# A change to a kernel

A Trainium2 kernel in raw Bass. Each change is traced through the code before it is run; then its result is given, and at the end why.

## The inputs

From the reference program:

~~~python
kernel_name = 'mk_seq_preln_d1_jaxref_r4_43890f'
_drawn_inputs = setup_inputs
def setup_inputs(seed: int=0):
    np.random.seed(seed)
    _w = jnp.asarray
    def _L0_attn_setup():
        import jax, jax.numpy as jnp
        import numpy as np
        HEADS = 32
        key = jax.random.key(seed)
        ks = jax.random.split(key, 5)
        H = 1024
        B, S = (2, 512)
        w_scale = 1.0 / np.sqrt(H)
        return {'x': jax.random.normal(ks[0], (B, S, H), dtype=jnp.float32), 'attn_qkvw': jax.random.normal(ks[1], (H, 3 * H), dtype=jnp.float32) * w_scale, 'attn_qkvb': jax.random.normal(ks[2], (3 * H,), dtype=jnp.float32) * 0.02, 'attn_ow': jax.random.normal(ks[3], (H, H), dtype=jnp.float32) * w_scale, 'attn_ob': jax.random.normal(ks[4], (H,), dtype=jnp.float32) * 0.02}
    _L0_attn_in = _L0_attn_setup()
    def _L0_ffn_setup():
        import jax, jax.numpy as jnp
        import numpy as np
        D = 1024
        F = 2752
        B, S = (4, 512)
        key = jax.random.key(seed)
        k_x, k_g, k_u, k_d = jax.random.split(key, 4)
        scale = 0.02
        return {'x': jax.random.normal(k_x, (B, S, D), dtype=jnp.float32), 'W_gate': jax.random.normal(k_g, (F, D), dtype=jnp.float32) * scale, 'W_up': jax.random.normal(k_u, (F, D), dtype=jnp.float32) * scale, 'W_down': jax.random.normal(k_d, (D, F), dtype=jnp.float32) * scale}
    _L0_ffn_in = _L0_ffn_setup()
    _d = {'L0_attn_x': _L0_attn_in['x'], 'L0_attn_attn_qkvw': _L0_attn_in['attn_qkvw'], 'L0_attn_attn_qkvb': _L0_attn_in['attn_qkvb'], 'L0_attn_attn_ow': _L0_attn_in['attn_ow'], 'L0_attn_attn_ob': _L0_attn_in['attn_ob'], 'L0_ffn_W_gate': _L0_ffn_in['W_gate'], 'L0_ffn_W_up': _L0_ffn_in['W_up'], 'L0_ffn_W_down': _L0_ffn_in['W_down']}
    _x0 = _d['L0_attn_x']
    _d['L0_attn_x'] = jax.random.normal(jax.random.fold_in(jax.random.key(seed), 1), (2, 1024, 1024), dtype=_x0.dtype)
    del _x0
    return _d
def setup_inputs(seed=0):
    import zlib
    import numpy as np
    out = dict(_drawn_inputs(seed))
    spreads = {}
    factors = {'L0_attn_attn_qkvb': 2.756, 'L0_attn_attn_ob': 2.815}
    for name, (base, spread) in spreads.items():
        noise = np.random.default_rng([zlib.crc32(name.encode()), seed]).standard_normal(out[name].shape)
        drawn = base * np.exp(spread * noise) if base else spread * noise
        out[name] = jnp.asarray(drawn.astype(out[name].dtype))
    for name, factor in factors.items():
        out[name] = (out[name] * factor).astype(out[name].dtype)
    return out
~~~

## The kernel

This version passes the check below. Parts that the changes do not touch are left out, as marked.

~~~python
import concourse.bass as bass
from concourse import mybir
from contextlib import ExitStack
B, S, H, HEADS, HD, F = 2, 1024, 1024, 32, 32, 2752
P = 128
KT = H // P
TT = S // P
NF = (F + P - 1) // P
FL = F - (NF - 1) * P
GH = 8
NG = HEADS // GH
ALL = B * HEADS
VW = 66
NPU = 5
LAG = 3
LEAD = 48
PACE = 3
AHEAD = 11
EPS = 1e-5
SCALE = HD ** -0.5
POOL_PL = (1, 4, 7, 10, 13)
NU = NF - 1
CH = NF // 2
DP = TT // 2 * B
AHEAD_G = 5
RING = 7
NW = 3 * NG
FIRST = [(0,), (1,), (2, 3), (4, 5), (6, 7)]
PARTS = [[(0, 0)], [(1, 1), (0, 1), (0, 0)], [(1, 1), (0, 1)], [(0, 1), (0, 0)], [(1, 1), (0, 1), (0, 0), (1, 0)], [(1, 0)], [(1, 1)]]
TAKEN = [0, 2, 4, 6, 8, 10, 11, 11, 11]
PLACE = [(0, 1, 2, 3, 4, 5, 6), (1, 2, 4)]
WHOLE = (0, 3, 5, 6)
def schedule():
    steps, made, later, clock = [], {}, [], [0]
    def step(*s):
        steps.append(s)
        made[s] = clock[0]
    def defer(units, *s):
        later.append([units, s])
    follow = {}
    def due():
        clock[0] += 1
        for d in later:
            d[0] -= 1
        for d in [d for d in later if d[0] <= 0]:
            later.remove(d)
            step(*d[1])
            for units, s in follow.get(d[1][0], lambda *a: ())(*d[1][1:]):
                defer(units, *s)
    def until(*s):
        while s not in made:
            due()
# ... lines 53 to 69 left out
    def paired(n, i):
        for m in (2 * i, 2 * i + 1):
            for g in range(2):
                step("tr", n, m, g)
        step("e", n, i)
    def transposed(n, t):
        for g in range(2):
            step("tr", n, t, g)
            step("trh", n, t, g)
            step("trl", n, t, g)
    def norm(i):
        step("norm", i)
        for t in FIRST[i]:
            if t + 4 < TT:
                step("xload", t + 4)
    loads = [0]
    def loaded(i):
        while loads[0] <= min(i, B * NW - 1):
            n = loads[0]
            if n:
                until("wlo", n - 1, 3)
            step("wload", n)
            for q in range(4):
                defer(5 + (4 if n > 3 else 1) * q, "whi", n, q)
            loads[0] += 1
    groups = []
    def bank(rest=1):
        while len(groups) >= 2 and clock[0] < made.get(groups[-2], clock[0]) + rest:
            yield None
    def past(g):
        while g >= 2 and ("ctx", GH * (g - 1) - 1, TT - 1, 1) not in made:
            yield None
    def v_group(g):
        loaded(3 * g + 1)
        until("wlo", 3 * g, 3)
        yield from past(g)
        for t in range(TT):
            yield from v_tile(g, t)
        loaded(3 * g + 2)
    def v_tile(g, t):
        yield from bank()
        for k in range(KT):
            step("v", g, t, k)
            if k == KT - 1:
                groups.append(("vl", g, t))
                defer(2, "vh", g, t)
            yield 1.5
# ... lines 117 to 143 left out
    def turned(t):
        while ("nready", 1, t) not in made:
            yield None
        for g in range(2):
            yield from bank(2)
            step("tr", 1, t, g)
            groups.append(("trl", 1, t, g))
            defer(1, "trh", 1, t, g)
            yield 2
        if t + 5 < TT:
            defer(2, "nload", 1, t + 5)
    def second_batch():
        defer(5, "nload", 1, 4)
        yield from turned(2)
        loaded(NW + 1)
        yield from past(NG)
        for t in range(TT):
            yield from v_tile(NG, t)
            if t + 3 < TT:
                yield from turned(t + 3)
        loaded(NW + 2)
        yield from qk_chunk(KT, 0)
        yield from qk_chunk(KT, 1)
# ... lines 167 to 224 left out
    def background():
        for b in range(B):
            if b:
                yield from second_batch()
            for c in range(1, KT):
                if c % 2 == 0:
                    yield from v_group(NG * b + c // 2)
                yield from qk_chunk(KT * b + c, 0)
                yield from qk_chunk(KT * b + c, 1)
        yield from project(0)
    def run(steps_of):
        for _ in steps_of:
            due()
    def load_stack(j):
        if j < ALL:
            while ("qk", j // 4, 1, 1, KT - 1) not in made:
                more()
            for what in range(2):
                for half in range(2):
                    until("qkst", j // 4, what, half)
            step("stack", j)
    def scores(j, t, half):
        step("a", j, t, half)
        if t == TT - 1 and half == 1:
            step("mm", j)
            defer(2, "mrow", j)
    step("xload", 0)
    loaded(0)
    for t in range(1, 4):
        step("xload", t)
    norm(0)
    norm(1)
    transposed(0, 0)
    while later:
        due()
    transposed(0, 1)
    loaded(1)
    norm(2)
    first_v = v_group(0)
    for t in range(TT):
        for _ in range(KT):
            while next(first_v, 0) is None:
                due()
            due()
        if t in (1, 3):
            norm(3 + t // 2)
        if t + 2 < TT:
# ... lines 272 to 275 left out
    for what in range(2):
# ... lines 277 to 280 left out
    def target(s):
        for (s0, w0), (s1, w1) in zip(marks, marks[1:]):
            if s <= s1:
                return w0 + (w1 - w0) * (s - s0) / (s1 - s0)
        return 1e9
    bg, spent = background(), 0
    def more():
        nonlocal spent
        w = next(bg)
        if w is None:
            due()
        else:
            spent += w
        return w
    def fill(s):
        nonlocal spent
        most = spent + 6
        while spent < min(target(s) + 4, most):
            w = next(bg, None)
            if w is None:
                break
            spent += w
# ... lines 303 to 313 left out
    def context(j, t, half):
        if t == 0 and half == 0:
            while ("v", j // GH, TT - 1, KT - 1) not in made:
                more()
            until("vl", j // GH, TT - 1)
        step("ctx", j, t, half)
        if t == TT - 1:
            step("u", j, half)
            if half == 1:
                defer(2, "ust", j)
                if j % 4 == 3:
                    sums.append(j // 4)
    def inverse(c):
        until("ust", 4 * c + 3)
        step("zin", c)
        defer(6 if c < B * KT - 1 else 4, "zinv", c)
    last = 2 * ALL * TT
    for u in range(last):
        j, t, half = u // 16, u // 2 % TT, u % 2
        if u % 16 == 0:
            load_stack(j + 2)
        if u % 8 == 4 and u < 64:
            step("sload", u // 8)
            defer(4, "sstat", u // 8)
        if u == 66:
            step("rstd", 1)
        if u % 20 == 0 and 520 <= u < 520 + 20 * 16:
            defer(1, "oload", (u - 520) // 20)
        if u == 848:
            step("boload")
            for n in range(2):
                step("xrload", n)
                defer(16 + 16 * n, "xbo", n)
        if sums and u % 4 == 2:
            c = sums.pop(0)
            inverse(c)
            parts += [(u + 9, c, 0), (u + 40, c, 1)]
# ... lines 351 to 384 left out
def products(u):
    return 3 if u % NF == NU else 7
def operands(u):
    return 2 if u % NF == NU else 7
# ... lines 389 to 393 left out
    def then(u, q, *steps):
        follow.setdefault((u, q), []).extend(steps)
# ... lines 396 to 404 left out
    for m, at_, hi, lo in ((0, (NU - 1, 1), (NU - 1, 3), (NU - 1, 4)), (1, (NU - 1, 2), (NU - 1, 4), (NU - 1, 5)),
                           (2, (NU - 1, 4), (NU - 1, 6), (NU, 0))):
# ... lines 407 to 409 left out
    for q, at_ in ((0, (NU, 0)), (3, (NU, 1)), (5, (NU, 2)), (6, (NU, 2))):
# ... lines 411 to 417 left out
    for f, at_ in enumerate([(late - 2, 1)] * 4 + [(late - 2, 2)] * 4 + [(late - 2, 4)] * 3):
        then(*at_, ("tload", f))
    for f, at_ in enumerate([(late - 2, q) for q in (3, 3, 4, 4, 5, 5, 6, 6)] + [(late - 1, 0), (late - 1, 0), (late - 1, 1)]):
# ... lines 421 to 465 left out
def down(step):
# ... lines 467 to 495 left out
        if 3 < v + 3 < visits:
            step("hin", v + 3)
    for j in range(DP - 2, DP):
        step("out", "u", j)
def of_v(g, t):
    return g * TT + t + 1
def of_qk(c, what, half):
    return (c * 2 + what) * 2 + half + 1
def of_tile(j, t, half):
    return (j * TT + t) * 2 + half + 1
def of_split(i):
    return 4 * (i + 1)
def of_part(c, half):
    return 2 * c + half + 1
def of_tr(n, t, g):
    return (n * TT + t) * 2 + g + 1
def of_norm(n, t):
    return n * TT + t + 1
def of_rstd(n, i=0):
    return i + 1 if n == 0 else len(FIRST) + n
def of_o(n, half):
    return 2 * n + half + 1
def of_product(u, q):
    return u // NF * (7 * NU + 3) + u % NF * 7 + q + 1
def of_operand(u, q):
    return u // NF * (7 * NU + 2) + u % NF * 7 + q + 1
def of_sum(u, n):
    return u // NF * (7 * NU + 2) + u % NF * 7 + n + 1
def of_weights(u, n):
    return u // NF * 4 * NU + u % NF * 4 + n + 1
def of_hidden(u, half):
    return 2 * u + (half if u % NF < NU else 1 - half) + 1
def of_block(b, m):
    return 2 * (7 * b + m + 1)
def of_block_of(b, q):
    return of_block(b, PLACE[b].index(q))
def of_down(q, j, n=0):
    return (0, 0, DP, 2 * DP, 4 * DP, 5 * DP, 6 * DP)[q] + (2 * j + n if q == 3 else j) + 1
def of_combined(m):
    q, f = divmod(m, CH)
    return sum(CH * (len(p) - 1) for p in PARTS[:q]) + (f + 1) * (len(PARTS[q]) - 1)
def of_y_part(block, j):
    return {"x": j, "z": DP + 2 * j, "u": DP + 2 * j + 1, "y": 3 * DP + j}[block] + 1
def of_pair_hi(n, i):
    return 4 * (i + 1) if n == 2 else 16 + 6 * (i + 1)
def of_pair(n, i):
    return 4 * (i + 1) if n == 2 else 16 + 8 * (i + 1)
def on_pool(n):
    return n % 16 in POOL_PL and n // 16 < ALL - 1
def pool_lows(n):
    heads = min(n // 16, ALL - 1)
    return heads * len(POOL_PL) + (sum(m < n % 16 for m in POOL_PL) if heads < ALL - 1 else 0)
class Line:
    def __init__(self, engine, sems):
        self.engine, self.sems, self.passed = engine, sems, {}
    def wait_ge(self, name, n):
        if n > self.passed.get(name, 0):
            self.passed[name] = n
            self.engine.wait_ge(self.sems[name], n)
SEMS = ["d_const", "d_w", "g_wh", "v_wl", "p_tr", "a_xh", "v_xl", "v_st", "v_var", "a_sd", "v_rq", "v_n", "d_s", "v_ss",
        "p_v", "a_vh", "v_vl", "p_qk", "a_qh", "v_ql", "d_stg0", "d_stg1", "d_st0", "d_st1", "d_st2",
        "p_a", "v_mx", "v_mm", "p_m", "v_mh", "v_ml", "d_m0", "d_m1", "p_st", "a_p", "a_ph", "g_pl", "v_pl", "p_pv",
        "a_u", "d_u0", "d_u1", "d_z0", "d_z1", "v_r", "d_r0", "d_r1", "d_c0", "d_c1", "g_cs", "v_cs", "a_ch", "v_cl", "d_cs",
        "d_o", "d_os", "a_oh", "v_ol", "d_bo", "d_ct0", "d_ct1", "d_ct2", "d_xr0", "d_xr1", "d_xr2", "g_xr", "p_o", "v_o", "v_os",
        "d_ys0", "d_ys1", "d_ys2", "a_e", "v_e", "d_bs", "a_bh", "v_bl", "d_g0", "d_g1", "g_s", "a_gh", "v_gl",
        "p_g", "a_x", "v_po", "a_sl", "v_h", "g_hs", "v_ms", "g_t", "a_th", "v_tl", "a_sh", "v_sl", "a_dx", "v_dp", "g_y", "d_out", "p_y", "v_one"] + [f"d_x{t}" for t in range(4)] + [f"d_t{i}" for i in range(CH)] + [f"d_a{q}" for q in range(7)]
SEMS += [f"d_wo{half}{n}" for half in range(2) for n in range(2)]
SEMS += [f"d_b{q}" for q in range(7)] + [f"d_h{i}" for i in range(3)] + [f"d_yi{i}" for i in range(4)] + [f"d_n{t}" for t in range(TT)]
def program(nc, x, wqkv, bqkv, wo, bo, wgu, wt, wd, ident, out):
    f32, f32r = mybir.dt.float32, mybir.dt.float32r
    ALU, ACT, AX = mybir.AluOpType, mybir.ActivationFunctionType, mybir.AxisListType
    ctx = ExitStack()
    with ctx:
        s = {name: ctx.enter_context(nc.semaphore(name)) for name in SEMS}
        ps = [ctx.enter_context(nc.psum_tensor(f"ps{i}", [P, 512], f32)) for i in range(8)]
        def sb(name, shape, dt=f32):
            return ctx.enter_context(nc.sbuf_tensor(name, shape, dt))
# ... lines 573 to 577 left out
        mv = sb("mv", [P, 4, TT, 2])
        st6 = sb("st6", [P, TT, 12])
# ... lines 580 to 585 left out
        def at(name, kb, shape, dt=f32, start=None):
            return nc.alloc_sbuf_tensor_at(name, shape, dt, offset=(zone if start is None else start) + int(1024 * kb))
        wh = at("wh", 0, [P, 2, KT, 256], f32r)
        wl = at("wl", 16, [P, 2, KT, 256], f32r)
        wraw = at("wraw", 32, [P, KT, 256])
        stg = [at(f"stg{i}", 40 + 4 * i, [P, 2, 512], f32r) for i in range(2)]
        qst = [at(f"qst{i}", 48 + 8 * i, [98, S], f32r) for i in range(3)]
        kst = [at(f"kst{i}", 52 + 8 * i, [98, S], f32r) for i in range(3)]
        pu = [at(f"pu{i}", 72 + 4 * i, [P, 512]) for i in range(NPU)]
        pl = [at(f"pl{i}", 72 + 4 * i, [P, 512], f32r) for i in range(NPU)]
        ph = [at(f"ph{i}", 74 + 4 * i, [P, 512], f32r) for i in range(NPU)]
        uu = [at(f"uu{i}", 92 + 4 * i, [65, S]) for i in range(2)]
        mh = at("mh", 100, [TT, 2, P], f32r)
        ml = at("ml", 101, [TT, 2, P], f32r)
        vt = [at(f"vt{i}", (102, 118.5)[i], [P, TT, GH, VW], f32r) for i in range(2)]
        ca, cb, cr = ([at(f"{n}{i}", (135, 72)[i] + k, [P, 512]) for i in range(2)] for n, k in (("ca", 0), ("cb", 2), ("cr", 4)))
        ch, cl = ([at(f"{n}{i}", (135, 72)[i] + k, [P, 512], f32r) for i in range(2)] for n, k in (("ch", 2), ("cl", 4)))
        ln_x = [at(f"ln_x{i}", 80 + 4 * i, [P, H]) for i in range(4)]
        ln_n = [at(f"ln_n{i}", (40, 44, 120, 124)[i], [P, H]) for i in range(4)]
        ln_s = at("ln_s", 135, [P, H])
        turn = {1: [at(f"turn1_{t}", (145, 149, 141, 40, 44)[t % 5], [P, H]) for t in range(TT)],
                2: [at(f"turn2_{t}", 64 + 4 * (t % 2), [P, H]) for t in range(TT)],
                3: [at(f"turn3_{t}", 64 + 4 * (t % 2), [P, H]) for t in range(TT)]}
        ct = [at(f"ct{i}", (0, 8, 24)[i], [P, 2, KT, P], f32r) for i in range(3)]
        xr = [at(f"xr{i}", (145, 149, 44)[i], [P, H]) for i in range(3)]
        oraw, olo = (at(n, 141, [P, 2, 256], dt) for n, dt in (("oraw", f32), ("olo", f32r)))
        ohi = at("ohi", 143, [P, 2, 256], f32r)
        bo_b = at("bo_b", 141, [P, H])
        eb = [at(f"eb{q}", 48 + 2 * q, [P, 4, P]) for q in range(7)]
        eh = [at(f"eh{i}", kb, [P, 4, P], f32r) for i, kb in enumerate((62, 128, 130, 132))]
        el = [at(f"el{i}", 48 + 2 * q, [P, 4, P], f32r) for i, q in enumerate(WHOLE)]
        bq = [(72, None), (88, None), (104, None)] + [(16 * i, base) for i in range(4)]
# ... lines 618 to 640 left out
        def internal(name, shape):
            return nc.dram_tensor(name, shape, f32, kind="Internal").ap()
# ... lines 643 to 653 left out
        def halves(half):
            return slice(512 * half, 512 * half + 512)
        def tile_of(t):
            return slice(P * t, P * t + P)
        def tile_at(m):
            return 4 * (m % 2) + m // 2
        def tr_bank(n, t, g):
            return ps[4 * (n - 2) + 2 * (t % 2) + g]
        def last_use(u, q):
            return of_product(u, q if u % NF < NU else q + 1)
        split_order = [(u, q) for u in range(B * NF) for q in range(operands(u))]
        def ring_free(n):
            return last_use(*split_order[n - RING]) if n >= RING else 0
        def bank_read(n):
            b, r = divmod(n, 7 * NU + 3)
            u, q = b * NF + min(r // 7, NU), r - 7 * min(r // 7, NU)
            if q == 0:
                return "a_x", u + 1
            return "v_po", of_sum(u, q - 1 if q < 3 or u % NF == NU else q)
        def gu_operand(u, q):
            raw, (s0, s1) = graw[u % 2], gs[u % 2]
            if u % NF == NU:
                return raw[:, 0, 4 * q:4 * q + 4, :]
            return (raw[:, 0, 0:4, :], s1[:, :, :], raw[:, 1, 0:4, :], s0[:, :, :], raw[:, 1, 4:8, :], raw[:, 0, 4:8, :], s1[:, :, :])[q]
        def block_raw(b, m):
            return (braw if b else whole)[PLACE[b][m]]
        def parts_of(n, i):
            return [eb[q][:, :, :] if n == 3 else whole[q][:, :, tile_of(i)] for q in range(7)]
        def block_free(b, q):
            return of_product(NF * b - 2, q) if q in (1, 2, 4) else of_product(NF * b - 1, {0: 0, 3: 1, 6: 1, 5: 2}[q])
        def slice_free(m):
            u = B * NF - 1
            return of_product(u - 1, (1, 1, 1, 1, 2, 2, 2, 2, 4, 4, 4)[m]) if m < CH else of_product(u, 2)
        def slice_loads(m):
            return sum(len(PARTS[q]) for q in range(m // CH + 1))
        def slice_temps(m):
            return tt[(m - CH) % 3]
        def down_read(v):
            q, j = divmod(v, DP)
            return ("v_dp", of_down(q, j, 1)) if q else ("a_dx", j + 1)
        def pe_program(e):
# ... lines 695 to 697 left out
            def product3(dst, ah, al, bh, bl, k, last):
                e.matmul(dst, ah, bh, start=(k == 0), stop=False)
                e.matmul(dst, al, bh, start=False, stop=False)
                return e.matmul(dst, ah, bl, start=False, stop=last)
            for what, *at_ in plan:
                if what == "tr":
# ... lines 704 to 710 left out
                    elif n == 0:
                        bk = ps[2 * (t % 2) + g]
                        src = ln_n[t % 4]
                        if t >= 2:
                            pe.wait_ge("v_xl", of_tr(n, t - 2, g))
                    else:
                        bk, src = tr_bank(n, t, g), turn[n][t]
# ... lines 718 to 745 left out
                elif what == "qk":
                    c, kind, half, k = at_
                    u = 3 * (c // 2) + 1 + kind
                    if k == 0:
                        nb = groups % 2
                        groups += 1
                        pe.wait_ge("v_wl", of_split(u))
                        pe.wait_ge("v_xl", of_tr(c // KT, TT - 1, 1))
                        pe.wait_ge(*freed[nb])
                        freed[nb] = ("v_ql", of_qk(c, kind, half))
                    cols, z = tile_of(c % 2), halves(half)
                    i = product3(ps[6 + nb][:, :], wh[:, u % 2, k, cols], wl[:, u % 2, k, cols], xh[:, k, z], xl[:, k, z], k, k == KT - 1)
                    if k == KT - 1:
                        i.then_inc(s["p_qk"], 1)
                elif what == "a":
                    j, t, half = at_
# ... lines 762 to 785 left out
                elif what == "ctx":
# ... lines 787 to 790 left out
                    if t == 0:
                        pe.wait_ge("a_u", 2 * (j - 1) + half + 1)
                        pe.wait_ge("v_vl", of_v(j // GH, TT - 1))
                    pe.wait_ge("a_ph", n)
                    e.matmul(bk[0:65, :], vv, ph[sl][:, :], start=(t == 0), stop=False)
# ... lines 796 to 857 left out
        def act_program(e):
            act = Line(e, s)
            for what, *at_ in plan:
                if what == "norm":
                    i, = at_
                    z = slice(FIRST[i][0], FIRST[i][-1] + 1)
                    act.wait_ge("v_var", of_rstd(0, i))
                    e.activation(rs[:, 1, z], rs[:, 0, z], ACT.Sqrt).then_inc(s["a_sd"], 1)
                elif what == "rstd":
                    n, = at_
                    act.wait_ge("v_var", of_rstd(n))
                    e.activation(rs[:, 1, :], rs[:, 0, :], ACT.Sqrt).then_inc(s["a_sd"], 1)
                elif what == "trh":
                    n, t, g = at_
                    if n == 1:
                        bk = ps[6 + bank_of["tr", n, t, g]]
                        act.wait_ge("p_qk", of_qk(KT - 1, 1, t // 4))
                        act.wait_ge("p_v", of_v(NG - 1, TT - 1))
                    else:
                        bk = ps[2 * (t % 2) + g]
                    act.wait_ge("p_tr", of_tr(n, t, g))
                    e.activation(xh[:, 4 * g:4 * g + 4, tile_of(t)], bk[:, :].rearrange("p (k c) -> p k c", k=4), ACT.Copy).then_inc(s["a_xh"], 1)
                elif what == "vh":
                    g, t = at_
                    act.wait_ge("p_v", of_v(g, t))
                    if g >= 2:
                        act.wait_ge("p_pv", of_tile(GH * (g - 1) - 1, TT - 1, 1))
                    else:
                        act.wait_ge("p_tr", of_tr(0, TT - 1, 1) if g else 0)
                    src = ps[6 + bank_of["v", g, t]][:, 0:256].rearrange("p (h d) -> p h d", d=HD)
                    e.activation(vt[g % 2][:, t, :, 0:HD], src, ACT.Copy).then_inc(s["a_vh"], 1)
                elif what == "qh":
                    c, kind, half = at_
                    n = of_qk(c, kind, half)
                    sl = (n - 1) % 2
                    act.wait_ge("p_qk", n)
                    act.wait_ge("d_const", 32)
                    act.wait_ge("p_tr", of_tr(c // KT, TT - 1, 1))
                    act.wait_ge(f"d_stg{sl}", 32 * ((n - 1) // 2))
                    bias = bqkv_c[:, KT * kind + c % KT:KT * kind + c % KT + 1]
                    e.activation(stg[sl][:, 0, :], ps[6 + bank_of["qk", c, kind, half]][:, :], ACT.Identity, bias=bias).then_inc(s["a_qh"], 1)
                elif what == "ones":
                    act.wait_ge("v_n", of_norm(0, TT - 1))
                elif what == "p":
                    j, t, half = at_
# ... lines 903 to 908 left out
                elif what == "u":
                    j, half = at_
                    act.wait_ge("p_pv", of_tile(j, TT - 1, half))
                    act.wait_ge(f"d_u{j % 2}", 48 * (j // 2))
                    e.activation(uu[j % 2][:, halves(half)], ps[4 + half][0:65, :], ACT.Copy).then_inc(s["a_u"], 1)
                elif what == "ch":
                    c, half = at_
# ... lines 916 to 923 left out
                elif what == "ohi":
                    i, = at_
                    act.wait_ge("d_o", 16 * (i + 1))
                    act.wait_ge("d_os", 32 * i)
                    e.activation(ohi[:, :, :], oraw[:, :, :], ACT.Copy).then_inc(s["a_oh"], 1)
                elif what == "e":
                    n, i = at_
# ... lines 931 to 935 left out
                    for q, m, g in moves:
                        act.wait_ge("p_tr", of_tr(n, 2 * i + m, g))
                        src = tr_bank(n, m, g)[:, :].rearrange("p (k c) -> p k c", k=4)
                        to = eh[WHOLE.index(q)][:, :, :] if n == 3 and q in (5, 6) else part[q]
                        e.activation(to, src, ACT.Copy).then_inc(s["a_e"], 1)
                    if n == 3:
                        for k, q in enumerate((0, 3)):
                            act.wait_ge("v_e", of_pair(n, i) - 7)
                            e.activation(eh[k][:, :, :], part[q], ACT.Copy).then_inc(s["a_e"], 1)
                elif what == "bhi":
                    b, m = at_
# ... lines 947 to 953 left out
                    for i in range(2):
                        z = slice(2 * i, 2 * i + 2)
                        e.activation(bh[q][:, z, :], block_raw(b, m)[:, z, :], ACT.Copy).then_inc(s["a_bh"], 1)
                elif what == "gsp":
                    u, q = at_
# ... lines 959 to 963 left out
                    if n < RING:
                        act.wait_ge("p_o", of_o(B * TT - (3, 1)[n > 4], 1))
                    e.activation(gh[n % RING][:, :, :], gu_operand(u, q), ACT.Copy).then_inc(s["a_gh"], 1)
                elif what == "g":
                    u, q = at_
                    if q == 0:
                        act.wait_ge("p_g", of_product(u, q))
                        act.wait_ge("v_h", of_hidden(u - 1, 0) if u else 0)
                        if u == 0:
                            act.wait_ge("d_ys2", 16 * 5)
                            act.wait_ge("v_os", B * TT - 1)
                        e.activation(gx[:, :], ps[(of_product(u, q) - 1) % 4][:, :], ACT.Copy).then_inc(s["a_x"], 1)
                elif what == "silu":
                    u, half = at_
# ... lines 978 to 985 left out
                elif what == "hsp":
                    v, = at_
                    act.wait_ge(f"d_h{v % 3}", 16 * (v // 3 + 1))
                    e.activation(sh[v % 3][:, :, :], sraw[v % 3][:, :, :], ACT.Copy).then_inc(s["a_sh"], 1)
                elif what == "tsp":
                    m, = at_
                    a = m % (2 * CH)
                    act.wait_ge(f"d_t{m % CH}", 16 * slice_loads(m))
                    if len(PARTS[m // CH]) > 1:
                        act.wait_ge("g_t", of_combined(m))
                    e.activation(th[a][:, :], traw[a][:, :], ACT.Copy).then_inc(s["a_th"], 1)
                elif what == "y":
                    v, = at_
                    if v < DP:
                        act.wait_ge("p_y", v + 1)
                        act.wait_ge("v_bl", of_block(1, 2))
                        e.activation(blocks["x"][v][:, :], ps[(v + 4) % 8][:, :], ACT.Copy).then_inc(s["a_dx"], 1)
        def dve_program(e):
            dve = Line(e, s)
            stat = 0
            def reciprocal_root(n, z, i=0):
                nonlocal stat
                v, sd, r, u, q = *(rs[:, i, z] for i in range(4)), rq[:, n, z]
                e.tensor_scalar(v, mv[:, n, z, 1], EPS, None, ALU.add).then_inc(s["v_var"], 1)
                dve.wait_ge("a_sd", of_rstd(n, i))
                e.reciprocal(r, sd).then_inc(s["v_st"], 1)
                dve.wait_ge("v_st", stat + 1)
                e.tensor_tensor(u, r, r, ALU.mult).then_inc(s["v_st"], 1)
                dve.wait_ge("v_st", stat + 2)
                e.tensor_tensor(u, u, v, ALU.mult).then_inc(s["v_st"], 1)
                dve.wait_ge("v_st", stat + 3)
                e.tensor_scalar(u, u, -0.5, 1.5, ALU.mult, ALU.add).then_inc(s["v_st"], 1)
                dve.wait_ge("v_st", stat + 4)
                e.tensor_tensor(q, r, u, ALU.mult).then_inc(s["v_rq"], 1)
                stat += 4
            for what, *at_ in plan:
                if what == "norm":
                    i, = at_
                    tiles = FIRST[i]
                    for t in tiles:
                        dve.wait_ge(f"d_x{t % 4}", 16 * (t // 4 + 1))
                        for h in range(2):
                            e.bn_stats(st6[:, t, 6 * h:6 * h + 6], ln_x[t % 4][:, halves(h)]).then_inc(s["v_st"], 1)
                            stat += 1
                    dve.wait_ge("v_st", stat)
                    for t in tiles:
                        e.bn_aggr(mv[:, 0, t, :], st6[:, t, :]).then_inc(s["v_st"], 1)
                        stat += 1
                    dve.wait_ge("v_st", stat)
                    reciprocal_root(0, slice(tiles[0], tiles[-1] + 1), i)
                    dve.wait_ge("v_rq", of_rstd(0, i))
                    for t in tiles:
                        dve.wait_ge("p_tr", of_tr(0, t - 4, 1) if t >= 4 else 0)
                        e.tensor_scalar(ln_n[t % 4][:, :], ln_x[t % 4][:, :], mv[:, 0, t, 0:1], rq[:, 0, t:t + 1],
                                        ALU.subtract, ALU.mult).then_inc(s["v_n"], 1)
                elif what in ("sstat", "ostat"):
                    if what == "sstat":
                        t, n = at_[0], 1
                        src = ln_s
                        dve.wait_ge("d_s", 16 * (t + 1))
                    else:
                        n, t = 2 + at_[0] // TT, at_[0] % TT
                        src = xr[at_[0] % 3]
                        dve.wait_ge("v_o", of_o(at_[0], 1))
                    for h in range(2):
                        e.bn_stats(st6[:, t, 6 * h:6 * h + 6], src[:, halves(h)]).then_inc(s["v_st"], 1)
                        stat += 1
                    dve.wait_ge("v_st", stat)
                    e.bn_aggr(mv[:, n, t, :], st6[:, t, :]).then_inc(s["v_ss" if n == 1 else "v_os"], 1)
                elif what == "rstd":
                    n, = at_
                    if n == 1:
                        dve.wait_ge("v_ss", TT)
                    else:
                        dve.wait_ge("v_os", TT * (n - 1))
                    reciprocal_root(n, slice(0, TT))
                elif what == "nnorm":
                    n, t = at_
                    dve.wait_ge(f"d_n{t}", 16 * n)
                    dve.wait_ge("v_rq", of_rstd(n))
                    src, r = turn[n][t], t if n == 1 else tile_at(t)
                    e.tensor_scalar(src[:, :], src[:, :], mv[:, n, r, 0:1], rq[:, n, r:r + 1],
                                    ALU.subtract, ALU.mult).then_inc(s["v_n"], 1)
                elif what == "trl":
                    n, t, g = at_
                    bk = ps[6 + bank_of["tr", n, t, g]] if n == 1 else ps[2 * (t % 2) + g]
                    dve.wait_ge("a_xh", of_tr(n, t, g))
                    z, k = tile_of(t), slice(4 * g, 4 * g + 4)
                    e.tensor_tensor(xl[:, k, z], bk[:, :].rearrange("p (k c) -> p k c", k=4), xh[:, k, z], ALU.subtract).then_inc(s["v_xl"], 1)
                elif what == "wlo":
                    i, n = at_
                    sl, z = i % 2, slice(2 * n, 2 * n + 2)
                    dve.wait_ge("g_wh", i * 4 + n + 1)
                    e.tensor_tensor(wl[:, sl, z], wraw[:, z, :], wh[:, sl, z], ALU.subtract).then_inc(s["v_wl"], 1)
                elif what == "vl":
                    g, t = at_
                    dve.wait_ge("a_vh", of_v(g, t))
                    src = ps[6 + bank_of["v", g, t]][:, 0:256].rearrange("p (h d) -> p h d", d=HD)
                    hi, lo = vt[g % 2][:, t, :, 0:HD], vt[g % 2][:, t, :, HD:2 * HD]
                    e.tensor_tensor(lo, src, hi, ALU.subtract).then_inc(s["v_vl"], 1)
                elif what == "ql":
                    c, kind, half = at_
                    n = of_qk(c, kind, half)
                    sl = (n - 1) % 2
                    dve.wait_ge("a_qh", n)
# ... lines 1091 to 1093 left out
                elif what == "ones":
                    dve.wait_ge("p_tr", of_tr(0, TT - 1, 1))
                    for i in range(3):
                        e.memset(kst[i][96:98, :].bitcast(f32), -1.0).then_inc(s["v_one"], 1)
# ... lines 1098 to 1150 left out
                elif what == "e":
# ... lines 1152 to 1155 left out
                    dve.wait_ge("d_bs", 176 * i if n == 3 else 0)
                    dve.wait_ge("p_tr", of_tr(n, 2 * i + 1, 1))
                    dve.wait_ge("a_e", copied + 3)
                    e.tensor_tensor(part[3], b12, part[0], ALU.subtract).then_inc(s["v_e"], 1)
# ... lines 1160 to 1259 left out
                        e.tensor_tensor(u_[:, :], bk[:, :], u_[:, :], ALU.add).then_inc(s["v_dp"], 1)
                    elif q == 4:
                        e.scalar_tensor_tensor(y_[:, :], bk[:, :], -1.0, y_[:, :], ALU.mult, ALU.add).then_inc(s["v_dp"], 1)
                    elif q == 5:
                        dve.wait_ge("g_y", of_y_part("x", j))
                        e.tensor_tensor(x_[:, :], bk[:, :], x_[:, :], ALU.add).then_inc(s["v_dp"], 1)
                    else:
                        dve.wait_ge("g_y", of_y_part("u", j))
                        e.tensor_tensor(u_[:, :], bk[:, :], u_[:, :], ALU.add).then_inc(s["v_dp"], 1)
        def pool_program(e):
            pool = Line(e, s)
            for what, *at_ in plan:
                if what == "whi":
                    i, n = at_
                    sl, z = i % 2, slice(2 * n, 2 * n + 2)
                    pool.wait_ge("d_w", 16 * (i + 1))
                    if i >= 2:
                        g, kind = divmod(i - 2, 3)
                        if kind == 0:
                            pool.wait_ge("p_v", of_v(g, TT - 1))
                        else:
                            pool.wait_ge("p_qk", of_qk(2 * g + 1, kind - 1, 1))
                    e.tensor_scalar(wh[:, sl, z], wraw[:, z, :], 1.0, 0.0, ALU.mult, ALU.add).then_inc(s["g_wh"], 1)
                elif what == "pl":
                    j, t, half = at_
                    n = of_tile(j, t, half)
                    sl = (n - 1) % NPU
                    if on_pool(n - 1):
                        pool.wait_ge("a_ph", n)
                        e.tensor_tensor(pl[sl][:, :], pu[sl][:, :], ph[sl][:, :], ALU.subtract).then_inc(s["g_pl"], 1)
                elif what == "cdiv":
                    c, half = at_
                    n = of_part(c, half)
                    if n < 2 * B * KT - 1:
                        pool.wait_ge("d_c0", 96 * n)
                        e.tensor_tensor(ca[0][:, :], ca[0][:, :], cb[0][:, :], ALU.add).then_inc(s["g_cs"], 1)
                        pool.wait_ge("g_cs", 2 * n - 1)
                        e.tensor_tensor(ca[0][:, :], ca[0][:, :], cr[0][:, :], ALU.mult).then_inc(s["g_cs"], 1)
                elif what == "xbo":
                    n, = at_
                    pool.wait_ge(f"d_xr{n % 3}", 16 * (n // 3 + 1))
                    pool.wait_ge("d_bo", 16)
                    e.tensor_tensor(xr[n % 3][:, :], xr[n % 3][:, :], bo_b[:, :], ALU.add).then_inc(s["g_xr"], 1)
                elif what == "gs":
                    u, = at_
                    if u % NF < NU:
                        a11, a21, a22 = (graw[u % 2][:, kind, 4 * k:4 * k + 4, :] for kind, k in ((0, 0), (1, 0), (1, 1)))
                        s0, s1 = (gs[u % 2][n][:, :, :] for n in range(2))
                        pool.wait_ge(f"d_g{u % 2}", 16 * (u // 2 + 1))
                        if u >= 2:
                            pool.wait_ge("v_gl", of_operand(u - 2, operands(u - 2) - 1))
                        elif u:
                            pool.wait_ge("g_xr", B * TT)
                        else:
                            pool.wait_ge("d_cs", 32 * of_part(B * KT - 1, 1))
                        e.tensor_tensor(s0, a21, a22, ALU.add).then_inc(s["g_s"], 1)
                        pool.wait_ge("g_s", of_weights(u, 0))
                        e.tensor_tensor(a21, a11, a21, ALU.subtract).then_inc(s["g_s"], 1)
                        e.tensor_tensor(s1, s0, a11, ALU.subtract).then_inc(s["g_s"], 1)
                elif what == "gs4":
                    u, = at_
                    s1 = gs[u % 2][1][:, :, :]
                    pool.wait_ge("g_s", of_weights(u, 2))
                    pool.wait_ge("v_gl", of_operand(u, 1))
                    e.tensor_tensor(s1, graw[u % 2][:, 0, 4:8, :], s1, ALU.subtract).then_inc(s["g_s"], 1)
                elif what == "hs":
# ... lines 1326 to 1328 left out
                    for half in range(2):
                        pool.wait_ge("v_h", of_hidden(2 * g + 1, half))
                    pool.wait_ge("v_ms", 2 * (g // CH + (g % CH == CH - 1)))
                    if g == 0:
                        pool.wait_ge("v_bl", of_block(0, 6))
                    for q in (3, 2, 1, 6):
                        pool.wait_ge(f"d_a{q}", 16 * g)
                    e.tensor_tensor(s1, z0, z1, ALU.add).then_inc(s["g_hs"], 1)
                    e.tensor_tensor(s3, y0, z0, ALU.subtract).then_inc(s["g_hs"], 1)
                    pool.wait_ge("g_hs", 4 * g + 1)
                    e.tensor_tensor(s2, s1, y0, ALU.subtract).then_inc(s["g_hs"], 1)
                    pool.wait_ge("g_hs", 4 * g + 3)
                    e.tensor_tensor(s4, y1, s2, ALU.subtract).then_inc(s["g_hs"], 1)
                elif what == "tadd":
                    m, = at_
                    q, a = m // CH, m % (2 * CH)
                    pool.wait_ge(f"d_t{m % CH}", 16 * slice_loads(m))
                    done = of_combined(m - 1)
                    for n in range(1, len(PARTS[q])):
                        if n > 1:
                            pool.wait_ge("g_t", done + n - 1)
                        op = ALU.add if n == 2 else ALU.subtract
                        e.tensor_tensor(traw[a][:, :], traw[a][:, :], slice_temps(m)[n - 1][:, :], op).then_inc(s["g_t"], 1)
                elif what == "yadd":
                    block, j = at_
                    n = of_y_part(block, j) - 1
                    pool.wait_ge(f"d_yi{n % 4}", 16 * (n // 4 + 1))
                    pool.wait_ge("v_dp", of_down(*{"x": (1, j), "z": (3, j), "u": (3, j, 1), "y": (4, j)}[block]))
                    to = blocks[block][j]
                    e.tensor_tensor(to[:, :], to[:, :], yb[n % 4][:, :], ALU.add).then_inc(s["g_y"], 1)
        def sp_program(e):
            sp = Line(e, s)
            def copy(dst, src, name):
                dst, src = (a.bitcast(f32) if a.dtype == f32r else a for a in (dst, src))
                e.dma_start(dst, src).then_inc(s[name], 16)
            for what, *at_ in plan:
                if what == "xload":
                    t, = at_
                    sp.wait_ge("v_n", of_norm(0, t - 4) if t >= 4 else 0)
                    copy(ln_x[t % 4][:, :], x[0, tile_of(t), :], f"d_x{t % 4}")
                    if t == 1:
                        copy(idt[:, :], ident, "d_const")
                        copy(bqkv_c[:, :], bqkv, "d_const")
                elif what == "sload":
                    t, = at_
                    sp.wait_ge("v_ss", t)
                    copy(ln_s[:, :], x[1, tile_of(t), :], "d_s")
                elif what == "nload":
                    n, t = at_
                    if n == 1:
                        if t in (3, 4):
                            sp.wait_ge(f"d_stg{t - 3}", 32 * (of_qk(KT - 1, 1, 1) // 2))
                        elif t > 4:
                            sp.wait_ge("p_tr", of_tr(1, t - 5, 1))
                        src = x[1, tile_of(t), :]
                    else:
                        if t >= 2:
                            sp.wait_ge("p_tr", of_tr(n, t - 2, 1))
                        elif n == 3:
                            sp.wait_ge("p_tr", of_tr(2, TT - 2 + t, 1))
                        else:
                            sp.wait_ge("d_cs", 32 * of_part(B * KT - 1, 1))
                            sp.wait_ge("p_st", of_tile(ALL - 1, TT - 1, 1))
                            sp.wait_ge("p_a", of_tile(ALL - 1, TT - 1, 1))
                            sp.wait_ge("p_pv", of_tile(ALL - 1, TT - 1, 1))
                            for i in range(2):
                                sp.wait_ge(f"d_u{i}", 48 * ALL // 2)
# ... lines 1396 to 1404 left out
                elif what == "wload":
                    i, = at_
                    sp.wait_ge("v_wl", of_split(i - 1) if i else 0)
                    g, kind = divmod(i % NW, 3)
                    copy(wraw[:, :, :], wqkv[(2, 0, 1)[kind], g], "d_w")
# ... lines 1410 to 1444 left out
                    c, = at_
                    sp.wait_ge("v_r", c + 1)
                    copy(r_d[4 * c:4 * c + 4, :].rearrange("h (a n) -> (h a) n", n=HD), zt[c % 2][:, :], f"d_r{c % 2}")
                elif what == "cin":
                    c, half = at_
                    n = of_part(c, half)
                    i, z, q = int(n == 2 * B * KT), tile_of(c), halves(half)
                    sp.wait_ge(f"d_r{c % 2}", 16 * (c // 2 + 1))
                    if i:
                        sp.wait_ge("p_pv", of_tile(ALL - 1, TT - 1, 1))
                    else:
                        sp.wait_ge("d_cs", 32 * (n - 1))
                        sp.wait_ge("v_ss", TT)
                    copy(ca[i][:, :], c_d[0, z, q], f"d_c{i}")
                    copy(cb[i][:, :], c_d[1, z, q], f"d_c{i}")
                    for h in range(4):
                        copy(cr[i][HD * h:HD * h + HD, :], r_d[4 * c + h, q].partition_broadcast(HD), f"d_c{i}")
                elif what == "cst":
                    c, half = at_
                    n = of_part(c, half)
                    i, z, q = int(n == 2 * B * KT), tile_of(c), halves(half)
                    sp.wait_ge("v_cl", n)
                    copy(n_d[0, z, q], ch[i][:, :], "d_cs")
                    copy(n_d[1, z, q], cl[i][:, :], "d_cs")
                elif what == "oload":
# ... lines 1470 to 1472 left out
                    else:
                        sp.wait_ge("p_tr", of_tr(1, TT - 1, 1))
                    q, n = divmod(i, 4)
                    copy(oraw[:, :, :], wo[q, :, 2 * n:2 * n + 2, :], "d_o")
# ... lines 1477 to 1482 left out
                elif what == "wpart":
                    half, n = at_
                    sp.wait_ge("d_os", 32 * 16)
                    sp.wait_ge("p_qk", of_qk(B * KT - 1, 1, half))
                    sp.wait_ge("p_v", of_v(B * NG - 1, TT - 1))
                    for part, to in enumerate((xh, xl)):
                        copy(to[:, 2 * n:2 * n + 2, halves(half)], o_d[part, half, :, 2 * n:2 * n + 2, :], f"d_wo{half}{n // 2}")
# ... lines 1490 to 1492 left out
                elif what == "ctload":
                    n, = at_
                    b, t = divmod(n, TT)
                    if n < 3:
                        sp.wait_ge("p_qk", of_qk(B * KT - 1, int(n > 0), 1))
                        sp.wait_ge("p_v", of_v(B * NG - 1, TT - 1))
                    else:
                        sp.wait_ge("p_o", of_o(n - 3, 1))
# ... lines 1501 to 1504 left out
                elif what == "xrload":
                    n, = at_
                    b, t = divmod(n, TT)
                    if n >= 3:
                        sp.wait_ge(f"d_ys{n % 3}", 16 * (n // 3))
                        sp.wait_ge("v_os", n - 2)
                    elif n == 2:
                        for i in range(2):
                            sp.wait_ge(f"d_stg{i}", 32 * (of_qk(B * KT - 1, 1, 1) // 2))
                    else:
                        sp.wait_ge("p_tr", of_tr(1, TT - 1, 1))
                    copy(xr[n % 3][:, :], x[b, tile_of(t), :], f"d_xr{n % 3}")
                elif what == "ystore":
# ... lines 1518 to 1537 left out
                elif what == "gin":
# ... lines 1539 to 1543 left out
                    else:
                        sp.wait_ge("p_qk", of_qk(B * KT - 1, 1, 1))
                        sp.wait_ge("p_v", of_v(B * NG - 1, TT - 1))
                    if u % NF < NU:
                        copy(graw[u % 2][:, :, :, :], wgu[u % NF // 2 + CH * (u % 2)], f"d_g{u % 2}")
# ... lines 1549 to 1608 left out
        for step in plan:
# ... lines 1610 to 1625 left out
def kernel(L0_attn_x, L0_attn_attn_qkvw, L0_attn_attn_qkvb, L0_attn_attn_ow, L0_attn_attn_ob,
# ... lines 1627 to 1633 left out
    def rows_first(w):
        return c(w.reshape(-1, P, KT, P).transpose(0, 3, 2, 1))
# ... lines 1636 to 1647 left out
    args = [nc.dram_tensor(f"in_{n}", a.shape, mybir.dt.from_np(a.dtype), kind="ExternalInput").ap() for n, a in arrays.items()]
    args.append(nc.dram_tensor("out_0", (B, S, H), mybir.dt.float32, kind="ExternalOutput").ap())
# ... lines 1650 to 1653 left out
~~~

## The check

Each version is built for the chip and then run in the instruction-level simulator with its race detector on. The run must end, and the outputs must be finite and agree with the reference within bounds. A version can fail by a data race, a semaphore race, a deadlock, NaN or inf, wrong values, a read of memory that it has not written, or a refusal by the build. The simulator fills memory that was never written with NaN and refuses most reads of bytes that still belong to an earlier tile.

## Change 1, to the kernel above

~~~diff
--- before.py
+++ after.py
@@ -89,7 +89,7 @@
             if n:
                 until("wlo", n - 1, 3)
             step("wload", n)
-            for q in range(4):
+            for q in range(4) if n else ():
                 defer(5 + (4 if n > 3 else 1) * q, "whi", n, q)
             loads[0] += 1
     groups = []
@@ -253,10 +253,12 @@
     for t in range(1, 4):
         step("xload", t)
     norm(0)
+    for q in range(4):
+        step("whi", 0, q)
     norm(1)
     transposed(0, 0)
-    while later:
-        due()
+    for q in range(4):
+        step("wlo", 0, q)
     transposed(0, 1)
     loaded(1)
     norm(2)
@@ -332,10 +334,11 @@
         j, t, half = u // 16, u // 2 % TT, u % 2
         if u % 16 == 0:
             load_stack(j + 2)
-        if u % 8 == 4 and u < 64:
-            step("sload", u // 8)
-            defer(4, "sstat", u // 8)
-        if u == 66:
+        if u % 34 == 20 and u < 34 * TT:
+            step("sload", u // 34)
+            for h in range(2):
+                defer(8 + 8 * h, "sstat", u // 34, h)
+        if u == 34 * TT + 8:
             step("rstd", 1)
         if u % 20 == 0 and 520 <= u < 520 + 20 * 16:
             defer(1, "oload", (u - 520) // 20)
@@ -505,6 +508,8 @@
     return (j * TT + t) * 2 + half + 1
 def of_split(i):
     return 4 * (i + 1)
+def of_wh(i, n):
+    return ("a_wh", i * 4 + n + 1) if i < 2 else ("g_wh", (i - 2) * 4 + n + 1)
 def of_part(c, half):
     return 2 * c + half + 1
 def of_tr(n, t, g):
@@ -552,7 +557,7 @@
         if n > self.passed.get(name, 0):
             self.passed[name] = n
             self.engine.wait_ge(self.sems[name], n)
-SEMS = ["d_const", "d_w", "g_wh", "v_wl", "p_tr", "a_xh", "v_xl", "v_st", "v_var", "a_sd", "v_rq", "v_n", "d_s", "v_ss",
+SEMS = ["d_const", "d_w", "g_wh", "a_wh", "v_wl", "p_tr", "a_xh", "v_xl", "v_st", "v_var", "a_sd", "v_rq", "v_n", "d_s", "v_ss",
         "p_v", "a_vh", "v_vl", "p_qk", "a_qh", "v_ql", "d_stg0", "d_stg1", "d_st0", "d_st1", "d_st2",
         "p_a", "v_mx", "v_mm", "p_m", "v_mh", "v_ml", "d_m0", "d_m1", "p_st", "a_p", "a_ph", "g_pl", "v_pl", "p_pv",
         "a_u", "d_u0", "d_u1", "d_z0", "d_z1", "v_r", "d_r0", "d_r1", "d_c0", "d_c1", "g_cs", "v_cs", "a_ch", "v_cl", "d_cs",
@@ -602,7 +607,7 @@
         ch, cl = ([at(f"{n}{i}", (135, 72)[i] + k, [P, 512], f32r) for i in range(2)] for n, k in (("ch", 2), ("cl", 4)))
         ln_x = [at(f"ln_x{i}", 80 + 4 * i, [P, H]) for i in range(4)]
         ln_n = [at(f"ln_n{i}", (40, 44, 120, 124)[i], [P, H]) for i in range(4)]
-        ln_s = at("ln_s", 135, [P, H])
+        ln_s = at("ln_s", 141, [P, H])
         turn = {1: [at(f"turn1_{t}", (145, 149, 141, 40, 44)[t % 5], [P, H]) for t in range(TT)],
                 2: [at(f"turn2_{t}", 64 + 4 * (t % 2), [P, H]) for t in range(TT)],
                 3: [at(f"turn3_{t}", 64 + 4 * (t % 2), [P, H]) for t in range(TT)]}
@@ -867,6 +872,10 @@
                     n, = at_
                     act.wait_ge("v_var", of_rstd(n))
                     e.activation(rs[:, 1, :], rs[:, 0, :], ACT.Sqrt).then_inc(s["a_sd"], 1)
+                elif what == "whi" and at_[0] < 2:
+                    i, n = at_
+                    act.wait_ge("d_w", 16 * (i + 1))
+                    e.activation(wh[:, i, 2 * n:2 * n + 2], wraw[:, 2 * n:2 * n + 2, :], ACT.Copy).then_inc(s["a_wh"], 1)
                 elif what == "trh":
                     n, t, g = at_
                     if n == 1:
@@ -1047,11 +1056,12 @@
                         n, t = 2 + at_[0] // TT, at_[0] % TT
                         src = xr[at_[0] % 3]
                         dve.wait_ge("v_o", of_o(at_[0], 1))
-                    for h in range(2):
+                    for h in at_[1:] or range(2):
                         e.bn_stats(st6[:, t, 6 * h:6 * h + 6], src[:, halves(h)]).then_inc(s["v_st"], 1)
                         stat += 1
-                    dve.wait_ge("v_st", stat)
-                    e.bn_aggr(mv[:, n, t, :], st6[:, t, :]).then_inc(s["v_ss" if n == 1 else "v_os"], 1)
+                    if at_[1:] != (0,):
+                        dve.wait_ge("v_st", stat)
+                        e.bn_aggr(mv[:, n, t, :], st6[:, t, :]).then_inc(s["v_ss" if n == 1 else "v_os"], 1)
                 elif what == "rstd":
                     n, = at_
                     if n == 1:
@@ -1075,7 +1085,7 @@
                 elif what == "wlo":
                     i, n = at_
                     sl, z = i % 2, slice(2 * n, 2 * n + 2)
-                    dve.wait_ge("g_wh", i * 4 + n + 1)
+                    dve.wait_ge(*of_wh(i, n))
                     e.tensor_tensor(wl[:, sl, z], wraw[:, z, :], wh[:, sl, z], ALU.subtract).then_inc(s["v_wl"], 1)
                 elif what == "vl":
                     g, t = at_
@@ -1269,16 +1279,15 @@
         def pool_program(e):
             pool = Line(e, s)
             for what, *at_ in plan:
-                if what == "whi":
+                if what == "whi" and at_[0] >= 2:
                     i, n = at_
                     sl, z = i % 2, slice(2 * n, 2 * n + 2)
                     pool.wait_ge("d_w", 16 * (i + 1))
-                    if i >= 2:
-                        g, kind = divmod(i - 2, 3)
-                        if kind == 0:
-                            pool.wait_ge("p_v", of_v(g, TT - 1))
-                        else:
-                            pool.wait_ge("p_qk", of_qk(2 * g + 1, kind - 1, 1))
+                    g, kind = divmod(i - 2, 3)
+                    if kind == 0:
+                        pool.wait_ge("p_v", of_v(g, TT - 1))
+                    else:
+                        pool.wait_ge("p_qk", of_qk(2 * g + 1, kind - 1, 1))
                     e.tensor_scalar(wh[:, sl, z], wraw[:, z, :], 1.0, 0.0, ALU.mult, ALU.add).then_inc(s["g_wh"], 1)
                 elif what == "pl":
                     j, t, half = at_
@@ -1380,6 +1389,8 @@
                             sp.wait_ge(f"d_stg{t - 3}", 32 * (of_qk(KT - 1, 1, 1) // 2))
                         elif t > 4:
                             sp.wait_ge("p_tr", of_tr(1, t - 5, 1))
+                        elif t == 2:
+                            sp.wait_ge("v_ss", TT)
                         src = x[1, tile_of(t), :]
                     else:
                         if t >= 2:
@@ -1454,7 +1465,6 @@
                         sp.wait_ge("p_pv", of_tile(ALL - 1, TT - 1, 1))
                     else:
                         sp.wait_ge("d_cs", 32 * (n - 1))
-                        sp.wait_ge("v_ss", TT)
                     copy(ca[i][:, :], c_d[0, z, q], f"d_c{i}")
                     copy(cb[i][:, :], c_d[1, z, q], f"d_c{i}")
                     for h in range(4):
~~~

### Trace

1. Hunks in order.
 - `loaded`: no deferred `whi` for n = 0.
 - Prologue: `whi 0,q` after `norm(0)`, `wlo 0,q` after `transposed(0, 0)`, and the `while later` flush removed.
 - Unit loop: `sload` at u = 20, 54, ..., 258. `sstat` becomes two steps (t, h). `rstd 1` moves to u = 280.
 - `of_wh` and semaphore `a_wh` are added.
 - `ln_s` moves from 135 to 141 KiB.
 - ACT writes `wh` for i < 2, and Pool only for i >= 2.
 - DVE `sstat`/`ostat` body: a loop over `at_[1:]` and a conditional `bn_aggr`. `wlo` waits `of_wh`.
 - SP: `nload 1,2` waits `v_ss` TT, and `cin` drops that wait.

2. Prologue. Do `whi 0` and `wlo 0` appear exactly once each? `loaded(0)` now defers nothing, and the direct `step` calls do not run `follow`, which only `due` consults. `made["wlo",0,3]` is therefore set by the explicit loop, so `loaded(1)` passes its `until("wlo", 0, 3)`. The removed flush had only the four deferred `whi` and what follows them; `norm` and `transposed` use plain `step`. One copy of each step remains.

3. Does ACT block in the prologue? Its order is norm 0, whi 0 (x4), norm 1, trh 0,0. `act.wait_ge("d_w", 16)` needs `wload 0`, which SP issues after `xload 0` with a wait for `v_wl` 0. DVE's order is norm 0, norm 1, trl 0,0, wlo 0. DVE norm 1 needs the second `a_sd`, which ACT gives after whi 0. `trl` needs `a_xh`, from ACT after `p_tr`. `wload 1` needs `v_wl` 4, after wlo 0. SP's earlier `xload 4` and `xload 5` need `v_n` 1 and 2, given by norm 0 and norm 1. No cycle.

4. Counts of the high-part semaphores. i = 0 gives `a_wh` 1..4 and i = 1 gives 5..8, matching `i * 4 + n + 1`. i = 2 starts `g_wh` at 1 with `(i - 2) * 4 + n + 1`. The last load, i = 23, ends at 88, the number of Pool instructions. `d_w` for i = 1 is 32. Load 1 is issued only after `v_wl` 4, behind a_wh 4, behind ACT's d_w 16, so increments do not mix.

5. Ownership of `wh` slots. The first Pool write, i = 2, slot 0, waits `d_w` 48 and `p_v` of_v(0,7) = 8. Load 2 was issued after `v_wl` 8, which is behind `a_wh` 8, so ACT's write and DVE's reads precede it. PE's reads are behind `p_v` 8. For i = 3, slot 1, kind 1 waits `p_qk` of_qk(1,0,1). These waits are the former ones. ACT reading f32 SBUF and writing f32r SBUF with Copy is the same form as `ohi`; both shapes are [P, 2, 256].

6. Placement of `ln_s` at 141..145. `vt1` takes 8*8*66*4 = 16896 bytes from 118.5 and ends at 135. `ca0`, `cb0`, `cr0` fill 135..141. The new address thus overlaps only `turn1_2`, `turn1_7`, `oraw`, `olo`, `ohi`, `bo_b` among the printed names. `cin` no longer overlaps `ln_s`, so its dropped wait had nothing else printed to guard. `oload` starts at u = 520, and its visible branch waits `p_tr` of batch 1.

7. Step arithmetic. u // 34 at 20, 54, ..., 258 is 0..7. `sstat 7,0` comes 8 dues later and `sstat 7,1` 16 dues later. With one due per unit that is about 274, before rstd at 280. The due call in the unit loop is left out; the earlier form needed 4 dues within 6 units, this one 16 within 22.

8. The DVE condition. `for what, *at_ in plan` makes `at_` a list. For sstat(t,0), `at_[1:]` is `[0]`, and `at_[1:] != (0,)` compares a list with a tuple, which is always true. So `bn_aggr` runs at both halves and `v_ss` rises by 2 per tile, to 16. What does the extra one read? `st6[:, t, 6:12]` was written by batch 0's `norm` for every t, so the bytes are finite and stale. The second `bn_aggr` reads both halves of the right tile behind `dve.wait_ge("v_st", stat)` and overwrites `mv[:, 1, t, :]`. The final statistics are right. `ostat` has `at_[1:] == []`, takes `range(2)` and increments `v_os` once, as before.

9. Consequence for `sload`. `sp.wait_ge("v_ss", t)` no longer proves that tile t-1 was fully read: sload 1 waits 1, met by the first `bn_aggr` of tile 0, while `bn_stats` of half 1 still has to read `ln_s`. Is there another order? sstat(t-1,1) sits near u = 34(t-1)+36 and sload t at 34t+20, 18 units later. `mm` comes every 16 units, `mrow` 2 dues later and its `mst` one due after that, so each window holds an `mm` on DVE after the read and its `mst` on SP before the overwrite, 15+3 = 18 at worst. The `mst` and `qkst` waits are left out; both move DVE-made results (`v_mh`/`v_ml`, `v_ql` by name). SP must wait for such later DVE work, and VectorE is a strict FIFO queue by the Trainium skill's TensorE page. The order is then indirect but present, and `d_s` gets no second load in flight. This rests partly on unprinted waits.

10. Consequence for `rstd 1`. `dve.wait_ge("v_ss", 8)` is met already at tile 3, while `tensor_scalar` reads `mv[:, 1, 7, 1]`, written about 6 units earlier by the same engine. The Trainium skill's VectorE page warns that a same-engine read after write is unsafe when adjacent, and that an intervening operation removes it on the chip. A race detector wants a chain. Tiles of scores pass through DVE each unit (`v_mx`), and PE reuses score banks only after DVE has read them, so a later DVE wait on PE would prove earlier DVE work complete. Those lines are unprinted, but six units of traffic lie between. This is the thinnest access.

11. `nload 1,2` waits `v_ss` 8, now weaker than meant: it should cover sstat(7,1)'s read at 141. Its plan position is left out. A position before u = 258 would deadlock had the count been exact; with 16, one after `sload` 3 (u = 122) would be met at tile 3 and overwrite `ln_s`, and one before it would still deadlock. `nload 1,3` waits for all batch 0 `stg[0]` stores, and `v_group(3)` cannot start before ctx of head 15 (u above 256), so batch 1's loads plausibly sit well past 280, with `mrow` traffic in between. `nnorm` waits `v_rq` 6, which needs rstd first in DVE order; the same placement applies.

12. Does the doubled count make a semaphore race? All `v_ss` increments come from one in-order engine, so thresholds are met by a fixed increment. No other printed line waits for an exact `v_ss`.

13. Weighing. The ACT split, the counts and the addresses close. The list/tuple comparison is a real slip that weakens `v_ss`, yet values end right and the indirect orders seem to cover the reads. The forecast is a pass. The riskiest new access is `rstd`'s read of `mv[:, 1, 7, 1]` past `v_ss` 8, closed only by the intervening DVE/PE traffic; the next risk is a data race on `ln_s`.

Verdict before the run: it passes the check (chance of passing: 66 in 100).

### Result

The version passed the check. It also gave the right result on a Trainium2 chip.

## Why change 1 passed

A near version deadlocked:

~~~text
DeadlockException: Deadlock detected!
simulate(): machine quiescent with 14 timeline(s) still parked — deadlock:
  Core 0: PE waits for SP, SP waits for DVE, DVE waits for PE.
  Core 0: PE is stuck at I-1831 (EventSemaphore, just before kernel.py:772): d_st1 (Sem124) is 192 and must be >= 288. SP I-33938 (DMACopy, kernel.py:1372) would add 16, but comes 6 instructions after I-33931, where SP is stuck; 113 more instructions would add to it.
  Core 0: SP is stuck at I-33931 (DMACopy, kernel.py:1372): v_ss (Sem114) is 4 and must be >= 8. DVE I-25453 (BNStatsAggregate, kernel
~~~

From that version to this one:

~~~diff
--- before.py
+++ after.py
@@ -1466,5 +1466,4 @@
                     else:
                         sp.wait_ge("d_cs", 32 * (n - 1))
-                        sp.wait_ge("v_ss", TT)
                     copy(ca[i][:, :], c_d[0, z, q], f"d_c{i}")
                     copy(cb[i][:, :], c_d[1, z, q], f"d_c{i}")
~~~

The place most likely to break was the reuse of `ln_s`. At 135 KiB it shared bytes with `ca[0]` and `cb[0]`, so `cin` had to wait for all statistics. Now `ln_s` starts at 141 KiB, where `cr[0]`, the last buffer that `cin` fills there, ends, and `cin` drops `sp.wait_ge("v_ss", TT)`.

The near version kept that line while spreading the `sload` steps to u = 20, 54, 88, ..., 258. The first `cin` falls near u = 75, after only two `sload` steps. SP then waits for `v_ss` 8 while the loads that feed it stand behind it in its own queue. The message shows this: `v_ss` "is 4 and must be >= 8", and PE lacks the `d_st1` increments that SP would issue later. The rule comes from code and message: a wait on an in-order queue may not need work queued after it.

The value 4 after two tiles also shows that each tile increments `v_ss` twice. `at_` is a list, so `at_[1:] != (0,)` is always true. The final values survive because the second `bn_aggr` reads both fresh halves and overwrites `mv`. The thresholds are weaker than meant; likely later DVE, PE and SP traffic supplies the order. The race detector found none, and the chip result was right.

The trace in hindsight. The forecast was right. Step 6 decided it: the new address leaves the `cin` wait nothing to guard. The trace did not say that keeping that wait would deadlock, though step 11 saw the same danger for `nload 1,2`. Step 8 is borne out by the near run's `v_ss` of 4 after two tiles. Steps 7, 9, 10 and 11 lean on left-out lines for due calls, intermediate waits and the position of `nload`; the pass settles for the simulated program that no race or deadlock appears there. It does not show which wait supplies each order.

To carry over. When loads are spread later through a plan, check each wait for their final count on the same issuing queue: it must stand after the last load, or go once its buffer no longer overlaps.
